# A change to a kernel

A Trainium2 kernel in raw Bass. Each change is traced through the code before it is run; then its result is given, and at the end why.

## The inputs

The reference program's inputs, by name, type and shape:

~~~text
L0_attn_x: float32 [8, 512, 512]
L0_attn_W_DQ: float32 [128, 512]
L0_attn_W_UQ: float32 [2048, 128]
L0_attn_W_QR: float32 [1024, 128]
L0_attn_W_DKV: float32 [128, 512]
L0_attn_W_UK: float32 [2048, 128]
L0_attn_W_UV: float32 [2048, 128]
L0_attn_W_KR: float32 [64, 512]
L0_attn_W_O: float32 [512, 2048]
L0_ffn_gate_w: float32 [8, 512]
L0_ffn_W: float32 [512, 512]
L0_ffn_atoms: float32 [64, 4096]
L0_ffn_expert_atom_weights: float32 [8, 64]
L0_ffn_importance: float32 [8, 4096]
L0_ffn_mask_idx: int32 [4096]
L0_c: float32 [8, 512]
L0_wmod: float32 [512, 3072]
~~~

## The kernel

This version passes the check below. Parts that the changes do not touch are left out, as marked.

~~~python
from contextlib import ExitStack
import concourse.bass as bass
from concourse import mybir
F32 = mybir.dt.float32
F32R = mybir.dt.float32r
I32 = mybir.dt.int32
U32 = mybir.dt.uint32
ALU = mybir.AluOpType
ACT = mybir.ActivationFunctionType
AX = mybir.AxisListType
B, S, D = 8, 512, 512
H, DH, DR, L = 16, 128, 64, 128
P = 128
NT = S // P
KT = D // P
E, NS, NA = 8, 4096, 64
ST = NS // P
NPAIR = H // 2
SCALE = float(DH + DR) ** -0.5
CLIP = 80.0
EPS = 1e-5
COL_BITS = D.bit_length() - 1
SCAT_B = ST // B
GROUPS = [[(0, 0)], [(1, 0), (3, S - P)], [(2, 0)]]
GCOLS = [S, S, S - 2 * P]
GOFF = [0, S, 2 * S]
# ... lines 27 to 32 stand in the diff
    count = [0]
    def link(ins):
        count[0] += 1
        ins.then_inc(semaphore, 1)
        eng.wait_ge(semaphore, base + (count[0] + 1))
        if apart:
            apart(eng)
    return link
def build(nc, x, wd, wuq, wuk, wuv, wqr, wo, gate, w, atoms, eaw, imp, idx_col, idx_row, c, wmod, consts, out):
    ctx = ExitStack()
    with ctx:
# ... lines 44 to 50 left out
        table_d = nc.dram_tensor("table_d", [D * D + P, E], F32, kind="Internal").ap()
# ... lines 52 to 58 left out
        ow = take(2 * H * D).rearrange("p (s h n) -> p s h n", s=2, h=H)
# ... lines 60 to 65 left out
        attn = take(4 * S).rearrange("p (j s n) -> p j s n", j=2, s=2)
# ... lines 67 to 77 left out
        ones = con[:, 2 * S + 3 * P + 9:2 * S + 4 * P + 9]
        work = sb("work", [P, 3 * NT * D])
        xres, xin, acc = (work[:, n * NT * D:(n + 1) * NT * D].rearrange("p (t n) -> p t n", t=NT) for n in range(3))
# ... lines 81 to 86 left out
        ck32, krot = small[:, 0:S], small[:, S:2 * S]
        qrot, h1t, zeros = tmp[:, 0, :], [tmp[:, 0, :], tmp[:, 1, :]], tmp[:, 1, S // 2:]
        wmb = [a.rearrange("p (k n) -> p k n", k=KT) for a in (work[:, 0:NT * D], small[:, 0:NT * D])]
        esum = tmp[:, 2, :]
        eq = tmp[:, 2, :].rearrange("p (u a n) -> p u a n", u=2, a=2)
# ... lines 92 to 95 left out
        cT = grow[:, 0:4 * KT * B].rearrange("p (a k b) -> p a k b", a=4, k=KT)
        went = grow[:, 4 * KT * B:4 * KT * B + ST * E].rearrange("p (t e) -> p t e", e=E)
        st6 = sb("st6", [P, NT, 6])
        mv = sb("mv", [P, NT, 2])
        rstd = sb("rstd", [P, NT])
        rl = sb("rl", [P, 2, NT])
        nr = sb("nr", [P, 3, NT])
        modT = sb("modT", [P, 4, KT, B])
        modb = sb("modb", [P, 4, KT])
# ... lines 105 to 118 left out
        gt = sb("gt", [P, 2, 3, E])
        lg = sb("lg", [P, 2, E])
        atoms_sb = work[0:NA, 0:NS // 2]
        sig = clipped[:, 0:3 * ST * E].rearrange("p (a t e) -> p a t e", a=3, e=E)
# ... lines 123 to 139 stand in the diff
            eng.sem_inc(s["passed"], 1)
        w_slot = [sem(f"head_w_in{n}") for n in range(2)]
        mod_slot = [sem(f"mod_in{n}") for n in range(2)]
        raw_slot = [sem(f"raw_in{n}") for n in range(2)]
# ... lines 144 to 152 left out
        wmod_t = wmod.rearrange("(k p) (g n) -> g p k n", p=P, g=6)
        wuq_t, wuk_t, wuv_t = (a.rearrange("(h d) l -> h d l", d=DH) for a in (wuq, wuk, wuv))
        wo_t = wo.rearrange("(h d) n -> h d n", d=DH)
        table_k = table_d[0:D * D, :].rearrange("(k p r) e -> k p (r e)", k=KT, p=P)
# ... lines 157 to 164 left out
        def _(sp):
            sp.dma_start(con[:, :], consts).then_inc(s["con_in"], 16)
            for name in counters:
                sp.sem_inc(s[name], 1 + free.get(name, 0))
# ... lines 169 to 175 left out
            sp.dma_start(cT[:, 0, :, :], c.rearrange("(k p) b -> p k b", p=P)).then_inc(s["c_in"], 16)
            sp.dma_start(gate_sb[:, :, :], gate.rearrange("(k p) e -> p k e", p=P)).then_inc(s["g_in"], 16)
            need(sp, "at_mm", 1)
            sp.dma_start(atoms_sb, atoms[:, NS // 2:NS]).then_inc(s["at_in"], 16)
            need(sp, "at_mm", 2)
            for g in range(6):
                if g == 1:
# ... lines 183 to 189 stand in the diff
                for n, src in enumerate((wuq_t, wuk_t, wuv_t)):
                    sp.dma_start(rawf[:, u, n * L:(n + 1) * L], src[h]).then_inc(raw_slot[u], 16)
                sp.dma_start(rawf[:, u, 3 * L:3 * L + D], wo_t[h]).then_inc(raw_slot[u], 16)
                sp.dma_start(rawf[:, u, 3 * L + D:4 * L + D], wqr[h]).then_inc(raw_slot[u], 16)
# ... lines 194 to 217 left out
            def load_tokens(b):
                sp.dma_start(xin, x_t[b]).then_inc(s["x_in"], 16)
            def load_residual(b):
                sp.dma_start(xres, x_t[b]).then_inc(s["xr_in"], 16)
                sp.dma_start(grow[:, :], gates_d[b, 0:D].partition_broadcast(P)).then_inc(s["ga_in"], 16)
# ... lines 223 to 254 left out
            for slot in range(2):
                sp.wait_ge(w_slot[slot], 16 * (B * NPAIR + 1))
            sp.dma_start(wrows, w_half).then_inc(s["w_in"], 16)
            sp.wait_ge(s["scat"], 16 * ST)
# ... lines 259 to 271 left out
            with sp.Fori(0, B - 1) as b:
                need(sp, "y", b * NT)
                sp.dma_start(grow[:, :], gates_d[b, D:2 * D].partition_broadcast(P)).then_inc(s["gb_in"], 16)
                for n in range(NT):
                    outputs(b, b * NT + n, n, True)
            sp.dma_start(grow[:, :], gates_d[B - 1, D:2 * D].partition_broadcast(P)).then_inc(s["gb_in"], 16)
# ... lines 278 to 282 left out
        def _(pool):
            pool.memset(zeros, 0.0).then_inc(s["zero_set"], 1)
            pool.wait_ge(s["zero_out"], 16 * (KT + 1))
            need(pool, "dest", 1)
            pool.wait_ge(s["gates_out"], 16)
            def low_rope(head, parity):
                need(pool, "qr_hi", head + 1)
                pool.tensor_tensor(qs[:, parity, 3, :], qrot, qs[:, parity, 2, :].bitcast(F32), ALU.subtract).then_inc(s["qr_lo"], 1)
            for t in range(NT):
                pool.memset(acc[:, t, :], 0.0).then_inc(s["acc0"], 1)
            def scatter(n):
                pool.tensor_copy(dcur[:, :], dest[:, bass.ds(n, 1)]).then_inc(s["cur"], 1)
                pool.tensor_copy(wcur[:, 0, :], went2[:, bass.ds(n, 1), :]).then_inc(s["cur"], 1)
                need(pool, "cur", n * 2 + 2)
                apart(pool)
                pool.indirect_dma_start(table_d, bass.IndirectOffsetOnAxis(ap=dcur[:, 0:1], axis=0), wcur[:, 0, :], None,
                                        compute_op=ALU.add).then_inc(s["scat"], 16)
            def scattered(n):
                pool.wait_ge(s["scat"], n * 16 + 16)
                apart(pool)
            def residual(b, some, more):
                if some[0] == 0:
# ... lines 305 to 311 stand in the diff
                    if more:
# ... lines 313 to 318 stand in the diff
                apart(pool)
                pool.tensor_copy(esum[:, 0:P], expo[:, 0:P]).then_inc(s["esum_step"], 1)
            def sum_rest(h):
                need(pool, "e32", h * 3 + 2)
                pool.tensor_tensor(esum[:, P:S], expo[:, P:S], expo[:, S:2 * S - P], ALU.add).then_inc(s["esum_step"], 1)
                need(pool, "esum_step", h * 3 + 2)
                pool.tensor_tensor(esum[:, 3 * P:S], esum[:, 3 * P:S], expo[:, 2 * S - P:2 * S], ALU.add).then_inc(s["esum_step"], 1)
                need(pool, "esum_step", h * 3 + 3)
                need(pool, "e32", h * 3 + 3)
                pool.tensor_tensor(esum[:, 2 * P:S], esum[:, 2 * P:S], expo[:, 2 * S:PCOLS], ALU.add).then_inc(s["esum"], 1)
            def step(h, parity, q=True):
                if q:
# ... lines 331 to 345 stand in the diff
                    low_rope(h + (n + 1), 1 - n)
                    sum_first(h + n)
                    if b is not None:
                        residual(b, (n * 2,), True)
# ... lines 350 to 378 stand in the diff
                for u in range(2):
                    act.wait_ge(raw_slot[u], m * 80 + 80)
                    act.wait_ge(set_slot[u], m * 16 + 1)
                    copy(wstage[:, u, 2, :], rawf[:, u, 3 * L + D:4 * L + D], "set_hi")
# ... lines 383 to 385 left out
                    act.activation(ow[:, 0, m * 2 + u, :], setB[u], ACT.Copy).then_inc(s["set_hi"], 1)
            def high_query(head, parity):
                need(act, "q_mm", head + 1)
                copy(qs[:, parity, 0, :], QP, "q_hi")
                need(act, "qr_t", head + 1)
                copy(qs[:, parity, 2, :], qrot, "qr_hi")
            def exps(head, parity, g):
                cols = slice(GOFF[g], GOFF[g] + GCOLS[g])
                need(act, "s_clip", head * 3 + (g + 1))
                act.activation(prob[:, parity, 0, cols], clipped[:, cols], ACT.Exp, scale=SCALE).then_inc(s["e_hi"], 1)
# ... lines 396 to 400 left out
            def high_token(b, k):
# ... lines 402 to 407 left out
                act.activation(h1t[k % 2], [QP, RP][k % 2], ACT.Identity,
                               bias=modb[:, 0, k:k + 1], scale=modb[:, 1, k:k + 1]).then_inc(s["h1_ev"], 1)
                need(act, "h1_ev", b * KT + (k + 1))
                copy(h1r[:, 0, k, :], h1t[k % 2], "h1_hi")
            def latents(b, h):
                need(act, "cq_mm", b + 1)
                copy(cq[:, 0, :], QP, "cq_hi")
                need(act, "ck_mm", b + 1)
                copy(ckT[:, 0, :], RP, "ck_hi")
                if h is not None:
                    need(act, "e_lo", h * 3)
# ... lines 419 to 424 stand in the diff
                act.activation(ck[:, 0, :, :], SC[2].rearrange("p (t n) -> p t n", t=NT), ACT.Copy).then_inc(s["ckt_hi"], 1)
            def step(h, parity, q=True, v=True, e=True, tokens=None):
                if q:
                    high_query(h + 1, 1 - parity)
                for g in range(3):
                    if e:
                        exps(h, parity, g)
                    if tokens is not None:
                        high_token(tokens, g)
                if tokens is not None:
                    high_token(tokens, 3)
                if v:
                    high_attn(h - 1, 1 - parity)
            def heads(b, tokens):
                step(b * H + 1, 1)
                with act.Fori(1, NPAIR - 1) as p:
                    h = b * H + p * 2
                    step(h, 0)
                    step(h + 1, 1)
                step(b * H + (H - 2), 0)
                step(b * H + (H - 1), 1, q=False, tokens=tokens)
# ... lines 446 to 457 stand in the diff
            with act.Fori(0, KT) as k:
                for n in range(4):
                    need(act, "ew_f", k * 4 + (n + 1))
                    act.activation(ew[:, 0, k, :, n * QD:(n + 1) * QD], tab[n].rearrange("p n e -> p e n"),
                                   ACT.Copy).then_inc(s["ew_hi"], 1)
            def modulate(t, u):
                need(act, "tr2", t + 1)
                for k in range(KT):
                    act.activation(hT[:, u, k, :], ps[:, 6, k * P:(k + 1) * P], ACT.Identity,
                                   bias=modb[:, 2, k:k + 1], scale=modb[:, 3, k:k + 1]).then_inc(s["h_ev"], 1)
# ... lines 468 to 481 left out
        def _(pe):
            def split3(o, wgt, act_, first=True, last=True):
                pe.matmul(o, wgt(0), act_(0), start=first, stop=False)
                pe.matmul(o, wgt(1), act_(0), start=False, stop=False)
                return pe.matmul(o, wgt(0), act_(1), start=False, stop=last)
            pe.wait_ge(s["con_in"], 16)
            need(pe, "sm", 2)
            pe.transpose(VP[0:NA, 0:E], smx[:, 2, :], ident[0:E, 0:E]).then_inc(s["sm_tr"], 1)
            need(pe, "smT_ev", 1)
            for half in range(2):
                pe.wait_ge(s["at_in"], 16 * (half + 1))
                for n in range(ST // 2):
                    t = half * (ST // 2) + n
# ... lines 495 to 516 stand in the diff
                for u in range(2):
                    pe.wait_ge(raw_slot[u], m * 80 + 80)
                    need(pe, "set_hi", m * 6 + u * 3)
                    need(pe, "set_lo", m * 6 + u * 3)
                    pe.matmul(setA[u], rawf[:, u, 0:L], rawf[:, u, L:2 * L], start=True, stop=True).then_inc(s["setA"], 1)
                    pe.matmul(setB[u], rawf[:, u, 2 * L:3 * L], rawf[:, u, 3 * L:3 * L + D], start=True, stop=True).then_inc(s["setB"], 1)
# ... lines 523 to 526 left out
            def queries(head, parity, nw):
                pe.wait_ge(w_slot[parity], nw * 16 + 16)
                need(pe, "q_hi", head)
                need(pe, "q_lo", head)
                split3(QP, lambda i: hw[:, parity, i, :], lambda i: cq[:, i, :]).then_inc(s["q_mm"], 1)
                need(pe, "qr_t", head)
                split3(RP, lambda i: hw[:, parity, 2 + i, :], lambda i: cq[:, i, :]).then_inc(s["qr_mm"], 1)
            def scores(head, parity, g):
                if g == 0:
                    need(pe, "q_lo", head + 1)
                    need(pe, "qr_lo", head + 1)
                need(pe, "s_clip", head * 3)
                for i, c0 in GROUPS[g]:
                    n = S - i * P
                    o = SC[g][:, c0:c0 + n]
                    keys = slice(i * P, (i + 1) * P)
                    split3(o, lambda k: ckT[:, k, keys], lambda k: qs[:, parity, k, i * P:S], last=False)
                    mm = split3(o, lambda k: kr[:, k, keys], lambda k: qs[:, parity, 2 + k, i * P:S], first=False)
                mm.then_inc(s["s_mm"], 1)
            def values(head, parity):
                need(pe, "a_lo", head)
                for n, (g, i, c0) in enumerate(PE_ORDER):
                    if n != 2:
                        need(pe, "e_lo", head * 3 + (g + 1))
                    cols = slice(GOFF[g] + c0, GOFF[g] + c0 + S - i * P)
                    mm = split3(VP[:, i * P:S], lambda k: ck[:, k, i, :], lambda k: prob[:, parity, k, cols], first=(n == 0), last=(n == 3))
                mm.then_inc(s["pv_mm"], 1)
# ... lines 554 to 567 stand in the diff
                    need(pe, "h1_ev", b * KT + (k - 1))
                for t in range(NT):
                    mm = pe.transpose([QP, RP][k % 2][:, t * P:(t + 1) * P], xin[:, t, k * P:(k + 1) * P], ident)
                mm.then_inc(s["tr"], 1)
            def down(bank, g, done):
                for k in range(KT):
                    mm = split3(bank, lambda i: wdr[:, i, k, g, :], lambda i: h1r[:, i, k, :], first=(k == 0), last=(k == KT - 1))
                mm.then_inc(s[done], 1)
            def latents(b, h):
# ... lines 577 to 586 left out
                if h is not None:
                    values(h - 1, 1)
                out(2)
                if h is not None:
# ... lines 591 to 604 stand in the diff
                if first is not None:
                    need(pe, "kr_lo", first + 1)
                    need(pe, "ckt_lo", first + 1)
                if v:
                    columns_of_sums(v[0])
                for g in range(3):
                    if sc:
                        scores(h, parity, g)
                    if tokens is not None:
# ... lines 614 to 623 stand in the diff
                h = b * H
                step(h + 1, 1, nw=b * NPAIR + 1, v=(h, 0))
                with pe.Fori(1, NPAIR - 1) as p:
                    h = b * H + p * 2
                    pair = b * NPAIR + p
                    step(h, 0, nw=pair, v=(h - 1, 1), o=(h - 2, 0, p * 2 - 2))
                    step(h + 1, 1, nw=pair + 1, v=(h, 0), o=(h - 1, 1, p * 2 - 1))
                h = b * H + (H - 2)
                step(h, 0, nw=b * NPAIR + (NPAIR - 1), v=(h - 1, 1), o=(h - 2, 0, H - 4))
                step(h + 1, 1, v=(h, 0), o=(h - 1, 1, H - 3), tokens=tokens)
# ... lines 634 to 646 stand in the diff
            step(None, 0, v=(h - 1, 1), o=(h - 2, 0, H - 2), sc=False)
            step(None, 1, o=(h - 1, 1, H - 1), sc=False)
            need(pe, "ew_lo", KT * 4 + 4)
            need(pe, "ew_hi", KT * 4)
            pe.wait_ge(s["g_in"], 16)
            def transposes(t, u):
                need(pe, "xnorm2", t + 1)
                need(pe, "h_ev", t * KT)
                for k in range(KT):
                    mm = pe.transpose(ps[:, 6, k * P:(k + 1) * P], xnt[u][:, k * P:(k + 1) * P], ident)
                mm.then_inc(s["tr2"], 1)
            def logits(t, u):
                need(pe, "h_lo", t + 1)
                need(pe, "gates", t)
                for k in range(KT):
                    mm = pe.matmul(ps[:, 7, 0:E], hT[:, u, k, :], gate_sb[:, k, :], start=(k == 0), stop=(k == KT - 1))
                mm.then_inc(s["lg_mm"], 1)
            def experts(t, u, some):
                for e in some:
                    need(pe, "e_acc", t * E + (e + 1))
                    for k in range(KT):
                        mm = split3(ps[:, e % 4, :], lambda i: hTr[:, u, i, k, :], lambda i: ew[:, i, k, e, :],
                                    first=(k == 0), last=(k == KT - 1))
                    mm.then_inc(s["e_mm"], 1)
# ... lines 671 to 686 left out
        def _(dve):
# ... lines 688 to 690 left out
            V.tensor_copy(onesr, ones).then_inc(s["ones_r"], 1)
            dve.wait_ge(s["eaw_in"], 16)
            link(V.tensor_reduce(sms[:, 2:3], smx[:, 0, :], AX.X, ALU.max))
            V.tensor_scalar(sms[:, 0:1], sms[:, 2:3], -1.0, None, ALU.mult).then_inc(s["sm"], 1)
            need(dve, "sm_e", 1)
            link(V.reciprocal(sms[:, 3:4], sms[:, 1:2]))
            V.tensor_scalar(smx[:, 2, :], smx[:, 1, :], sms[:, 3:4], None, ALU.mult).then_inc(s["sm"], 1)
            need(dve, "sm_tr", 1)
            V.tensor_copy(smT[:, :], VP[0:NA, 0:E]).then_inc(s["smT_ev"], 1)
            need(dve, "imp_e", 1)
            link(V.tensor_scalar(sig[:, 2, :, :], sig[:, 1, :, :], 1.0, None, ALU.add))
# ... lines 702 to 707 stand in the diff
            link(V.tensor_tensor(sidx[:, 3, :], sidx[:, 1, :], sidx[:, 2, :], ALU.bitwise_or))
            link(V.tensor_copy(sidf[:, 0, :], sidx[:, 3, :]))
            link(V.tensor_copy(sidf[:, 1, :], sidx[:, 0, :]))
            dve.wait_ge(s["rows_in"], 16)
            with dve.Fori(0, ST // 2) as m:
                need(dve, "eq_mm", m * 2)
                need(dve, "later", m * 2)
                for u in range(2):
                    here = rows[:, bass.ds((m * 2 + u) * P, P)]
                    col = sidf[:, 1, bass.ds(m * 2 + u, 1)]
                    V.tensor_scalar(eq[:, u, 0, :], here, col, None, ALU.is_equal).then_inc(s["eq"], 1)
                    V.scalar_tensor_tensor(out=eq[:, u, 1, :], in0=here, scalar=col, in1=later, op0=ALU.is_equal, op1=ALU.mult,
                                           accum_out=sidf[:, 2, bass.ds(m * 2 + u, 1)]).then_inc(s["later"], 1)
# ... lines 721 to 723 left out
            for u in range(2):
                link(V.tensor_copy(w2[:, u], SC[1 + u][:, 0:ST // 2 * E].rearrange("p (m e) -> p m e", e=E)))
            link(V.tensor_scalar(sidf[:, 3, :], sidf[:, 2, :], 0.0, None, ALU.is_gt))
            link(V.tensor_scalar(sidf[:, 2, :], sidf[:, 0, :], trash, None, ALU.subtract))
# ... lines 728 to 737 stand in the diff
                link(V.tensor_scalar(modT[:, n], mt[:, n], 1.0 if n % 2 else 0.0, None, ALU.add))
            for n, bank in enumerate((QP, RP)):
                row, aux = mrow[:, n * D:(n + 1) * D], mrow2[:, n * D:(n + 1) * D]
                link(V.tensor_scalar(row, bank[0:B, :], 0.0, 2.0, ALU.is_ge, ALU.mult))
                link(V.tensor_scalar(row, row, 1.0, None, ALU.subtract))
                link(V.tensor_tensor(aux, bank[0:B, :], row, ALU.mult))
                V.scalar_tensor_tensor(out=row, in0=aux, scalar=0.25, in1=row, op0=ALU.max, op1=ALU.mult).then_inc(s["row_ev"], 1)
            need(dve, "wd_hi", 1)
            V.tensor_tensor(wdr[:, 1].rearrange("p k g n -> p (k g n)"), wdraw.rearrange("p k g n -> p (k g n)"), wdr[:, 0].bitcast(F32).rearrange("p k g n -> p (k g n)"), ALU.subtract).then_inc(s["wd_lo"], 1)
            with dve.Fori(0, H // 2) as m:
                for u in range(2):
                    h = m * 2 + u
                    need(dve, "set_hi", h * 3 + 4)
                    V.tensor_tensor(wstage[:, u, 3, :], rawf[:, u, 3 * L + D:4 * L + D], wstage[:, u, 2, :].bitcast(F32), ALU.subtract).then_inc(s["set_lo"], 1)
                    need(dve, "set_hi", h * 3 + 5)
                    V.tensor_tensor(wstage[:, u, 1, :], setA[u], wstage[:, u, 0, :].bitcast(F32), ALU.subtract).then_inc(s["set_lo"], 1)
                    need(dve, "set_hi", h * 3 + 6)
# ... lines 755 to 769 stand in the diff
                V.tensor_tensor(qrot, RP, cosin, ALU.mult).then_inc(s["qr_t"], 1)
            def low_query(head, parity):
                need(dve, "q_hi", head + 1)
                V.tensor_tensor(qs[:, parity, 1, :], QP, qs[:, parity, 0, :].bitcast(F32), ALU.subtract).then_inc(s["q_lo"], 1)
            def clip(head, g):
# ... lines 775 to 777 left out
                for i, c0 in GROUPS[g]:
                    n = S - i * P
                    ins = V.scalar_tensor_tensor(out=clipped[:, GOFF[g] + c0:GOFF[g] + c0 + n], in0=SC[g][:, c0:c0 + n], scalar=-CLIP,
                                                 in1=bound[:, 0:n], op0=ALU.max, op1=ALU.min)
                ins.then_inc(s["s_clip"], 1)
            def low_prob(head, parity, g):
                cols = slice(GOFF[g], GOFF[g] + GCOLS[g])
                need(dve, "e32", head * 3 + (g + 1))
                V.tensor_tensor(prob[:, parity, 1, cols], expo[:, cols], prob[:, parity, 0, cols].bitcast(F32), ALU.subtract).then_inc(s["e_lo"], 1)
            def low_attn(head, j):
                need(dve, "a_hi", head + 1)
# ... lines 789 to 811 stand in the diff
            def latents(b, h):
                def out(t):
# ... lines 814 to 820 stand in the diff
                out(0)
                need(dve, "ck32", b + 1)
                V.tensor_tensor(ckT[:, 1, :], RP, ckT[:, 0, :].bitcast(F32), ALU.subtract).then_inc(s["ck_lo"], 1)
                out(1)
                if h is not None:
                    low_attn(h - 1, 1)
                out(2)
# ... lines 828 to 833 stand in the diff
                V.tensor_tensor(ck[:, 1].rearrange("p t n -> p (t n)"), SC[2], ck[:, 0].bitcast(F32).rearrange("p t n -> p (t n)"), ALU.subtract).then_inc(s["ckt_lo"], 1)
            def step(h, parity, q=True, sc=True, v=None, o=None, tokens=None):
                if q:
# ... lines 837 to 843 stand in the diff
                    if sc:
                        clip(h, g)
                    if o:
                        add_out(*o, g)
                    if tokens is not None and g:
                        low_token(tokens, g - 1)
                if sc:
                    low_prob(h, parity, 0)
                    low_prob(h, parity, 1)
                if tokens is not None:
# ... lines 854 to 870 stand in the diff
                with dve.Fori(1, NPAIR - 1) as p:
                    h = b * H + p * 2
                    step(h, 0, v=(h - 1, 1), o=(h - 2, 0))
                    step(h + 1, 1, v=(h, 0), o=(h - 1, 1))
# ... lines 875 to 895 stand in the diff
            step(None, 0, q=False, sc=False, v=(h - 1, 1), o=(h - 2, 0))
            step(None, 1, q=False, sc=False, o=(h - 1, 1))
            dve.wait_ge(s["w_in"], 16)
            with dve.Fori(0, KT) as k:
                def add_dense(n):
                    dve.wait_ge(tab_slot[n], k * 16 + 16)
                    wr = wrows[:, k, n * QD:(n + 1) * QD].rearrange("p (n e) -> p n e", e=1).broadcast_to([P, QD, E])
                    V.tensor_tensor(tab[n], tab[n], wr, ALU.add).then_inc(s["ew_f"], 1)
                def low_weights(n):
                    need(dve, "ew_hi", k * 4 + (n + 1))
                    high, low = (ew[:, i, k, :, n * QD:(n + 1) * QD] for i in range(2))
                    V.tensor_tensor(low, tab[n].rearrange("p n e -> p e n"), high.bitcast(F32), ALU.subtract).then_inc(s["ew_lo"], 1)
# ... lines 908 to 916 left out
            def statistics(b, t, n):
# ... lines 918 to 923 left out
                V.tensor_scalar(xnt[u], xt[n], mv[:, u, 0:1], rstd[:, u:u + 1], ALU.subtract, ALU.mult).then_inc(s["xnorm2"], 1)
            def low_tokens(t, u):
                need(dve, "h_hi", t + 1)
                V.tensor_tensor(hTr[:, u, 1], hT[:, u], hTr[:, u, 0].bitcast(F32), ALU.subtract).then_inc(s["h_lo"], 1)
            def top_two(t, u):
# ... lines 929 to 932 left out
                V.tensor_scalar(gw[:, u, 0:1], top[:, u, 1:2], top[:, u, 0:1], None, ALU.subtract).then_inc(s["lg_d"], 1)
                link(V.max_index(topi[:, u, :], top[:, u, :], lg[:, u, :]))
                link(V.tensor_copy(topf[:, u, :], topi[:, u, :]))
            def gates_of(t, u):
# ... lines 937 to 943 left out
                V.tensor_tensor(gt[:, u, 2, :], gt[:, u, 0, :], gt[:, u, 1, :], ALU.add).then_inc(s["gates"], 1)
            def add_experts(t, u, some):
                for e in some:
                    need(dve, "e_mm", t * E + (e + 1))
                    if e == 0:
                        need(dve, "gates", t + 1)
                        V.tensor_scalar(accE[u], ps[:, 0, :], gt[:, u, 2, 0:1], None, ALU.mult).then_inc(s["e_acc"], 1)
                    else:
                        need(dve, "e_acc", t * E + (e + 4))
                        V.scalar_tensor_tensor(out=accE[u], in0=ps[:, e % 4, :], scalar=gt[:, u, 2, e:e + 1], in1=accE[u],
                                               op0=ALU.mult, op1=ALU.add).then_inc(s["e_acc"], 1)
            def token_tile(b, n, b_next, more):
                t, u = b * NT + n, n % 2
                n_next = (n + 1) % NT
                if more:
                    if n_next == 0:
                        V.tensor_copy(modb[:, :, :], modT[:, :, :, b_next]).then_inc(s["modb2"], 1)
# ... lines 961 to 978 left out
                V.tensor_tensor(yt[n], accE[u], xt[n], ALU.add).then_inc(s["y"], 1)
# ... lines 980 to 1031 left out
~~~

## The check

Each version is built for the chip and then run in the instruction-level simulator with its race detector on. The run must end, and the outputs must be finite and agree with the reference within bounds. A version can fail by a data race, a semaphore race, a deadlock, NaN or inf, wrong values, a read of memory that it has not written, or a refusal by the build. The simulator fills memory that was never written with NaN and refuses most reads of bytes that still belong to an earlier tile.

## Change 1, to the kernel above

~~~diff
--- before.py
+++ after.py
@@ -27,6 +27,7 @@
 PCOLS = sum(GCOLS)
 PE_ORDER = [(0, 0, 0), (1, 1, 0), (1, 3, S - P), (2, 2, 0)]
 CONS = 4 * P + 9
+MOD_ORDER = (0, 1, 3, 4, 2, 5)
 STEPS = 4
 NEWTON = 3 + 3 * STEPS
 def linker(eng, semaphore, base, apart=None):
@@ -123,17 +124,19 @@
         ps = ctx.enter_context(nc.psum_tensor("ps", [P, 8, S], F32))
         setA, setB = [ps[:, 3, 0:P], ps[:, 0, 0:P]], [ps[:, 4, :], ps[:, 1, :]]
         SC = [ps[:, 0, :], ps[:, 1, :], ps[:, 2, :]]
-        QP, RP, VP, LP, OP = ps[:, 3, :], ps[:, 4, :], ps[:, 5, :], ps[:, 6, :], ps[:, 7, :]
+        QP, RP, VP = ps[:, 3, :], ps[:, 4, :], ps[:, 5, :]
+        OP = [ps[:, 6, :], ps[:, 7, :]]
+        LC = ps[:, 2, 2 * P:2 * P + NT]
         names = """con_in c_in wd_in wd_hi wd_lo g_in silu_e silu modT_mm modT_ev row_mm row_ev gates_out
              setA setB set_hi set_lo
             eaw_in at_in at_mm imp_in imp_e sm_e sm sm_tr smT_ev ent idx_in rows_in eq eq_mm dest zero_set zero_out scat cur later
-            x_in xr_in ga_in modb norm tr h1_ev h1_hi h1_lo cq_mm ck_mm kr_mm cq_hi cq_lo ck_hi ck32 ck_lo ckt_mm ckt_hi ckt_lo kr_t kr_fold kr_hi kr_lo
+            x_in xr_in ga_in modb bn bn_aggr root newton norm tr h1_ev h1_hi h1_lo cq_mm ck_mm kr_mm cq_hi cq_lo ck_hi ck32 ck_lo ckt_mm ckt_hi ckt_lo kr_t kr_fold kr_hi kr_lo
             q_mm qr_mm q_hi q_lo qr_t qr_hi qr_lo s_mm s_clip e32 e_hi e_lo pv_mm esum esum_step lcol rl a_hi a_lo o_mm o_add acc0 x1g x1 x1_out
             ch0 ch1 ch2 w_in ew_f ew_hi ew_lo gb_in modb2 xnorm2 tr2 h_ev h_hi h_lo lg_mm lg_d lg_e gates
             passed gated e_mm e_acc y ones_r""".split()
         s = {n: sem(n) for n in names}
         counters = [n for n in names if not n.endswith(("_in", "_out")) and n not in ("scat", "passed")]
-        free = {"e_acc": 4, "ew_lo": 4, "set_hi": 3, "set_lo": 3}
+        free = {"e_acc": 4, "o_add": 1, "ew_lo": 4, "set_hi": 3, "set_lo": 3}
         def need(eng, name, n):
             eng.wait_ge(s[name], n + 1)
         def apart(eng):
@@ -183,7 +186,7 @@
                     need(sp, "ent", 1)
                 if g > 1:
                     need(sp, "modT_mm", g - 1)
-                sp.dma_start(wmb[g % 2], wmod_t[g]).then_inc(mod_slot[g % 2], 16)
+                sp.dma_start(wmb[g % 2], wmod_t[MOD_ORDER[g]]).then_inc(mod_slot[g % 2], 16)
             need(sp, "modT_mm", 5)
             sp.dma_start(wdraw, wd.rearrange("(k p) g n -> p k g n", p=P)).then_inc(s["wd_in"], 16)
             def head_raw(h, u):
@@ -305,7 +308,7 @@
                     pool.wait_ge(s["ga_in"], b * 16 + 16)
                     pool.wait_ge(s["xr_in"], b * 16 + 16)
                 for t in some:
-                    need(pool, "o_add", b * (H * NT) + (H - 1) * NT + (t + 1))
+                    need(pool, "o_add", b * (H * NT) + (H - 1) * NT + (t + 2))
                     pool.tensor_tensor(acc[:, t, :], acc[:, t, :], grow[:, :], ALU.mult).then_inc(s["x1g"], 1)
                     need(pool, "x1g", b * NT + (t + 1))
                     pool.tensor_tensor(xres[:, t, :], xres[:, t, :], acc[:, t, :], ALU.add).then_inc(s["x1"], 1)
@@ -313,6 +316,18 @@
                         need(pool, "x1", b * NT + (t + 1))
                         apart(pool)
                         pool.memset(acc[:, t, :], 0.0).then_inc(s["acc0"], 1)
+            def newton(b):
+                v, y, a = (nr[:, k, :] for k in range(3))
+                need(pool, "root", b + 1)
+                link = linker(pool, s["newton"], b * (4 * STEPS))
+                for n in range(STEPS):
+                    link(pool.tensor_tensor(a, y, y, ALU.mult))
+                    link(pool.tensor_tensor(a, a, v, ALU.mult))
+                    link(pool.tensor_scalar(a, a, -0.5, 1.5, ALU.mult, ALU.add))
+                    link(pool.tensor_tensor(y if n < STEPS - 1 else rstd[:, :], a, y, ALU.mult))
+            def normalise(b, some):
+                for t in some:
+                    pool.tensor_scalar(xin[:, t, :], xin[:, t, :], mv[:, t, 0:1], rstd[:, t:t + 1], ALU.subtract, ALU.mult).then_inc(s["norm"], 1)
             def sum_first(h):
                 need(pool, "lcol", h)
                 need(pool, "e32", h * 3 + 1)
@@ -331,15 +346,24 @@
                     low_rope(h + 1, 1 - parity)
                 sum_first(h)
                 sum_rest(h)
-            def heads(b):
+            def heads(b, tokens):
                 with pool.Fori(0, SCAT_B - 1) as m:
                     scatter(b * SCAT_B + m)
                     for n in range(4):
                         step(b * H + m * 4 + (n + 2), n % 2)
                     scattered(b * SCAT_B + m)
                 scatter(b * SCAT_B + (SCAT_B - 1))
-                step(b * H + (H - 2), 0)
-                step(b * H + (H - 1), 1, q=False)
+                if tokens is not None:
+                    newton(tokens)
+                h = b * H + (H - 2)
+                low_rope(h + 1, 1)
+                sum_first(h)
+                if tokens is not None:
+                    normalise(tokens, range(0, 2))
+                sum_rest(h)
+                if tokens is not None:
+                    normalise(tokens, range(2, NT))
+                step(h + 1, 1, q=False)
                 scattered(b * SCAT_B + (SCAT_B - 1))
             def first_heads(h, b):
                 for n in range(2):
@@ -350,29 +374,32 @@
                     sum_rest(h + n)
                     if b is not None:
                         residual(b, (n * 2 + 1,), True)
+            newton(0)
+            normalise(0, range(NT))
             low_rope(0, 0)
             first_heads(0, None)
             with pool.Fori(0, B - 1) as b:
-                heads(b)
+                heads(b, b + 1)
                 low_rope(b * H + H, 0)
                 first_heads(b * H + H, b)
-            heads(B - 1)
+            heads(B - 1, None)
             residual(B - 1, range(NT), False)
         @block.scalar
         def _(act):
             def copy(dst, src, done):
                 act.activation(dst, src, ACT.Copy).then_inc(s[done], 1)
-            need(act, "zero_set", 1)
-            for k in range(KT):
-                act.dma_start(table_k[k].rearrange("p (r n) -> p r n", n=S // 2),
-                              zeros.rearrange("p (r n) -> p r n", r=1).broadcast_to([P, 2 * E, S // 2])).then_inc(s["zero_out"], 16)
-            act.dma_start(table_d[D * D:D * D + P, :], zeros[:, 0:E]).then_inc(s["zero_out"], 16)
             need(act, "sm", 1)
             act.activation(smx[:, 1, :], smx[:, 0, :], ACT.Exp, bias=sms[:, 0:1], accum_out=sms[:, 1:2]).then_inc(s["sm_e"], 1)
             act.wait_ge(s["imp_in"], 16)
             act.activation(sig[:, 1, :, :], sig[:, 0, :, :], ACT.Exp, scale=-1.0).then_inc(s["imp_e"], 1)
             act.wait_ge(s["c_in"], 16)
             act.activation(cT[:, 1, :, :], cT[:, 0, :, :], ACT.Exp, scale=-1.0).then_inc(s["silu_e"], 1)
+            need(act, "zero_set", 1)
+            need(act, "ent", 1)
+            for k in range(KT):
+                act.dma_start(table_k[k].rearrange("p (r n) -> p r n", n=S // 2),
+                              zeros.rearrange("p (r n) -> p r n", r=1).broadcast_to([P, 2 * E, S // 2])).then_inc(s["zero_out"], 16)
+            act.dma_start(table_d[D * D:D * D + P, :], zeros[:, 0:E]).then_inc(s["zero_out"], 16)
             act.wait_ge(s["wd_in"], 16)
             copy(wdr[:, 0], wdraw, "wd_hi")
             with act.Fori(0, H // 2) as m:
@@ -419,6 +446,7 @@
                 copy(ck32, RP, "ck32")
                 if h is not None:
                     high_attn(h - 1, 1)
+                high_query(b * H, 0)
                 need(act, "kr_fold", b + 1)
                 copy(kr[:, 0, :], SC[1], "kr_hi")
                 need(act, "ckt_mm", b + 1)
@@ -446,12 +474,10 @@
             for k in range(KT):
                 high_token(0, k)
             latents(0, None)
-            high_query(0, 0)
             step(0, 0, v=False)
             with act.Fori(0, B - 1) as b:
                 heads(b, b + 1)
                 latents(b + 1, b * H + H)
-                high_query(b * H + H, 0)
                 step(b * H + H, 0, v=False)
             heads(B - 1, None)
             high_attn(B * H - 1, 1)
@@ -495,22 +521,23 @@
                     mm = pe.matmul(SC[0][:, t * E:(t + 1) * E], atoms_sb[:, n * P:(n + 1) * P], smT[:, :], start=True, stop=True)
                 mm.then_inc(s["at_mm"], 1)
             need(pe, "ent", 1)
-            with pe.Fori(0, ST // 2) as m:
+            need(pe, "silu", 1)
+            for m in range(ST // 2):
                 for u in range(2):
                     need(pe, "eq", m * 2 + (u + 1))
-                    pe.matmul(SC[1 + u][:, bass.ds(m * E, E)], eq[:, u, 0, :], went[:, m * 2 + u, :], start=True, stop=True).then_inc(s["eq_mm"], 1)
-            need(pe, "silu", 1)
-            for g in range(6):
-                pe.wait_ge(mod_slot[g % 2], 16 * (g // 2 + 1))
-                if g in (2, 5):
-                    for k in range(KT):
-                        mm = pe.matmul((QP, RP)[g // 3][0:B, :], cT[:, 3, k, :], wmb[g % 2][:, k, :], start=(k == 0), stop=(k == KT - 1))
-                else:
-                    n = g if g < 2 else g - 1
-                    for m in range(KT):
-                        for k in range(KT):
-                            mm = pe.matmul(VP[:, (n * KT + m) * B:(n * KT + m + 1) * B], wmb[g % 2][:, k, m * P:(m + 1) * P], cT[:, 3, k, :],
-                                           start=(k == 0), stop=(k == KT - 1))
+                    pe.matmul(SC[1 + u][:, m * E:(m + 1) * E], eq[:, u, 0, :], went[:, m * 2 + u, :], start=True, stop=True).then_inc(s["eq_mm"], 1)
+                g, n = m // KT, m % KT
+                if n == 0:
+                    pe.wait_ge(mod_slot[g % 2], 16 * (g // 2 + 1))
+                for k in range(KT):
+                    mm = pe.matmul(VP[:, (g * KT + n) * B:(g * KT + n + 1) * B], wmb[g % 2][:, k, n * P:(n + 1) * P], cT[:, 3, k, :],
+                                   start=(k == 0), stop=(k == KT - 1))
+                if n == KT - 1:
+                    mm.then_inc(s["modT_mm"], 1)
+            for g in range(2):
+                pe.wait_ge(mod_slot[g], 48)
+                for k in range(KT):
+                    mm = pe.matmul((QP, RP)[g][0:B, :], cT[:, 3, k, :], wmb[g][:, k, :], start=(k == 0), stop=(k == KT - 1))
                 mm.then_inc(s["modT_mm"], 1)
             need(pe, "row_ev", 2)
             with pe.Fori(0, H // 2) as m:
@@ -554,14 +581,15 @@
             def columns_of_sums(head):
                 need(pe, "esum", head + 1)
                 need(pe, "rl", head)
+                need(pe, "s_clip", head * 3 + 3)
                 for t in range(NT):
-                    mm = pe.matmul(LP[:, t:t + 1], esum[:, t * P:(t + 1) * P], ones[:, 0:1], start=True, stop=True)
+                    mm = pe.matmul(LC[:, t:t + 1], esum[:, t * P:(t + 1) * P], ones[:, 0:1], start=True, stop=True)
                 mm.then_inc(s["lcol"], 1)
             def project(head, j, place, t):
                 if t == 0:
                     need(pe, "a_lo", head + 1)
                 need(pe, "o_add", head * NT + t)
-                split3(OP, lambda k: attn[:, j, k, t * P:(t + 1) * P], lambda k: ow[:, k, place, :]).then_inc(s["o_mm"], 1)
+                split3(OP[t % 2], lambda k: attn[:, j, k, t * P:(t + 1) * P], lambda k: ow[:, k, place, :]).then_inc(s["o_mm"], 1)
             def transpose_tokens(b, k):
                 need(pe, "norm", b * NT + NT)
                 if k >= 2:
@@ -591,14 +619,15 @@
                     need(pe, "s_clip", h * 3)
                 down(SC[0], 2, "kr_mm")
                 out(3)
+                need(pe, "cq_lo", b + 1)
+                need(pe, "ck_lo", b + 1)
+                queries(b * H, 0, b * NPAIR)
                 need(pe, "kr_t", b + 1)
                 pe.matmul(SC[1], fold, krot, start=True, stop=True).then_inc(s["kr_fold"], 1)
                 need(pe, "ck32", b + 1)
                 for t in range(NT):
                     mm = pe.transpose(SC[2][:, t * P:(t + 1) * P], ck32[:, t * P:(t + 1) * P], ident)
                 mm.then_inc(s["ckt_mm"], 1)
-                need(pe, "cq_lo", b + 1)
-                need(pe, "ck_lo", b + 1)
             def step(h, parity, nw=None, v=None, o=None, sc=True, tokens=None, first=None):
                 if nw is not None:
                     queries(h + 1, 1 - parity, nw)
@@ -614,10 +643,10 @@
                         transpose_tokens(tokens, g)
                     if o:
                         project(*o, g)
+                if tokens is not None:
+                    transpose_tokens(tokens, 3)
                 if v:
                     values(*v)
-                if tokens is not None:
-                    transpose_tokens(tokens, 3)
                 if o:
                     project(*o, 3)
             def heads(b, tokens):
@@ -634,13 +663,11 @@
             for k in range(KT):
                 transpose_tokens(0, k)
             latents(0, None)
-            queries(0, 0, 0)
             step(0, 0, nw=0, first=0)
             with pe.Fori(0, B - 1) as b:
                 heads(b, b + 1)
                 h = b * H + H
                 latents(b + 1, h)
-                queries(h, 0, b * NPAIR + NPAIR)
                 step(h, 0, nw=b * NPAIR + NPAIR, first=b + 1, o=(h - 1, 1, H - 1))
             heads(B - 1, None)
             h = B * H
@@ -702,6 +729,10 @@
             link(V.reciprocal(sig[:, 1, :, :], sig[:, 2, :, :]))
             need(dve, "at_mm", 2)
             V.tensor_tensor(went[:, :, :].rearrange("p t e -> p (t e)"), SC[0][:, 0:ST * E], sig[:, 1, :, :].rearrange("p t e -> p (t e)"), ALU.mult).then_inc(s["ent"], 1)
+            need(dve, "silu_e", 1)
+            link(V.tensor_scalar(cT[:, 2, :, :], cT[:, 1, :, :], 1.0, None, ALU.add))
+            link(V.reciprocal(cT[:, 1, :, :], cT[:, 2, :, :]))
+            V.tensor_tensor(cT[:, 3, :, :], cT[:, 0, :, :], cT[:, 1, :, :], ALU.mult).then_inc(s["silu"], 1)
             dve.wait_ge(s["idx_in"], 16)
             link(V.tensor_scalar(sidx[:, 1, :], sidx[:, 0, :], D - 1, COL_BITS, ALU.bitwise_and, ALU.logical_shift_left))
             link(V.tensor_scalar(sidx[:, 2, :], sidx[:, 0, :], COL_BITS, None, ALU.logical_shift_right))
@@ -728,10 +759,6 @@
             link(V.tensor_tensor(sidf[:, 4, :], sidf[:, 2, :], sidf[:, 3, :], ALU.mult))
             link(V.tensor_tensor(sidf[:, 3, :], sidf[:, 0, :], sidf[:, 4, :], ALU.subtract))
             V.tensor_copy(dest[:, :], sidf[:, 3, :]).then_inc(s["dest"], 1)
-            need(dve, "silu_e", 1)
-            link(V.tensor_scalar(cT[:, 2, :, :], cT[:, 1, :, :], 1.0, None, ALU.add))
-            link(V.reciprocal(cT[:, 1, :, :], cT[:, 2, :, :]))
-            V.tensor_tensor(cT[:, 3, :, :], cT[:, 0, :, :], cT[:, 1, :, :], ALU.mult).then_inc(s["silu"], 1)
             need(dve, "modT_mm", 6)
             mt = VP[:, 0:4 * KT * B].rearrange("p (g k b) -> p g k b", g=4, k=KT)
             for n in range(4):
@@ -755,15 +782,22 @@
                     V.tensor_tensor(ow[:, 1, h, :], setB[u], ow[:, 0, h, :].bitcast(F32), ALU.subtract).then_inc(s["set_lo"], 1)
             def inverse_root(link, t0, n):
                 v, y, a = (nr[:, k, t0:t0 + n] for k in range(3))
-                bits = nr.bitcast(I32)
-                link(V.tensor_scalar(v, mv[:, t0:t0 + n, 1], EPS, None, ALU.add))
-                link(V.tensor_scalar(bits[:, 2, t0:t0 + n], bits[:, 0, t0:t0 + n], 1, None, ALU.logical_shift_right))
-                link(V.tensor_scalar(bits[:, 1, t0:t0 + n], bits[:, 2, t0:t0 + n], -1.0, float(0x5F3759DF), ALU.mult, ALU.add))
+                first_root(link, t0, n, None)
                 for step in range(STEPS):
                     link(V.scalar_tensor_tensor(out=a, in0=y, scalar=-0.5, in1=y, op0=ALU.mult, op1=ALU.mult))
                     link(V.tensor_tensor(a, a, v, ALU.mult))
                     link(V.scalar_tensor_tensor(out=y if step < STEPS - 1 else rstd[:, t0:t0 + n], in0=a, scalar=1.5, in1=y,
                                                 op0=ALU.add, op1=ALU.mult))
+            def first_root(link, t0, n, done):
+                v = nr[:, 0, t0:t0 + n]
+                bits = nr.bitcast(I32)
+                link(V.tensor_scalar(v, mv[:, t0:t0 + n, 1], EPS, None, ALU.add))
+                link(V.tensor_scalar(bits[:, 2, t0:t0 + n], bits[:, 0, t0:t0 + n], 1, None, ALU.logical_shift_right))
+                ins = V.tensor_scalar(bits[:, 1, t0:t0 + n], bits[:, 2, t0:t0 + n], -1.0, float(0x5F3759DF), ALU.mult, ALU.add)
+                if done:
+                    ins.then_inc(s[done], 1)
+                else:
+                    link(ins)
             def rotate(head):
                 need(dve, "qr_mm", head + 1)
                 need(dve, "qr_lo", head)
@@ -789,23 +823,27 @@
                 V.tensor_tensor(attn[:, j, 1, :], VP, attn[:, j, 0, :].bitcast(F32), ALU.subtract).then_inc(s["a_lo"], 1)
             def inverse_sums(head, parity):
                 need(dve, "lcol", head + 1)
-                V.reciprocal(rl[:, parity, :], LP[:, 0:NT]).then_inc(s["rl"], 1)
+                V.reciprocal(rl[:, parity, :], LC).then_inc(s["rl"], 1)
             def add_out(head, parity, t):
                 need(dve, "o_mm", head * NT + (t + 1))
                 if t == 0:
                     need(dve, "rl", head + 1)
-                V.scalar_tensor_tensor(out=acc[:, t, :], in0=OP, scalar=rl[:, parity, t:t + 1], in1=acc[:, t, :],
+                V.scalar_tensor_tensor(out=acc[:, t, :], in0=OP[t % 2], scalar=rl[:, parity, t:t + 1], in1=acc[:, t, :],
                                        op0=ALU.mult, op1=ALU.add).then_inc(s["o_add"], 1)
-            def normalise(b):
+            def statistics_of(b):
                 link = linker(dve, s["ch1"], b * K1, apart)
                 V.tensor_copy(modb[:, :, :], modT[:, :, :, b]).then_inc(s["modb"], 1)
                 dve.wait_ge(s["x_in"], b * 16 + 16)
                 for t in range(NT):
-                    link(V.bn_stats(st6[:, t, :], xin[:, t, :]))
-                    link(V.bn_aggr(mv[:, t, :], st6[:, t, :]))
-                inverse_root(link, 0, NT)
+                    V.bn_stats(st6[:, t, :], xin[:, t, :]).then_inc(s["bn"], 1)
                 for t in range(NT):
-                    V.tensor_scalar(xin[:, t, :], xin[:, t, :], mv[:, t, 0:1], rstd[:, t:t + 1], ALU.subtract, ALU.mult).then_inc(s["norm"], 1)
+                    need(dve, "bn", b * NT + (t + 1))
+                    apart(dve)
+                    ins = V.bn_aggr(mv[:, t, :], st6[:, t, :])
+                    if t < NT - 1:
+                        ins.then_inc(s["bn_aggr"], 1)
+                link(ins)
+                first_root(link, 0, NT, "root")
             def low_token(b, k):
                 need(dve, "h1_hi", b * KT + (k + 1))
                 V.tensor_tensor(h1r[:, 1, k, :], h1t[k % 2], h1r[:, 0, k, :].bitcast(F32), ALU.subtract).then_inc(s["h1_lo"], 1)
@@ -814,7 +852,7 @@
                     if h is not None:
                         add_out(h - 2, 0, t)
                 if h is not None:
-                    need(dve, "o_add", (h - 2) * NT)
+                    need(dve, "o_add", (h - 2) * NT + 1)
                     inverse_sums(h - 1, 1)
                 need(dve, "cq_hi", b + 1)
                 V.tensor_tensor(cq[:, 1, :], QP, cq[:, 0, :].bitcast(F32), ALU.subtract).then_inc(s["cq_lo"], 1)
@@ -828,6 +866,8 @@
                 need(dve, "kr_mm", b + 1)
                 V.tensor_tensor(krot, SC[0], cosin, ALU.mult).then_inc(s["kr_t"], 1)
                 out(3)
+                rotate(b * H)
+                low_query(b * H, 0)
                 need(dve, "kr_hi", b + 1)
                 V.tensor_tensor(kr[:, 1, :], SC[1], kr[:, 0, :].bitcast(F32), ALU.subtract).then_inc(s["kr_lo"], 1)
                 need(dve, "ckt_hi", b + 1)
@@ -837,7 +877,7 @@
                     rotate(h + 1)
                     low_query(h + 1, 1 - parity)
                 if v and o:
-                    need(dve, "o_add", o[0] * NT)
+                    need(dve, "o_add", o[0] * NT + 1)
                 if v:
                     inverse_sums(*v)
                 for g in range(3):
@@ -854,17 +894,17 @@
                     low_token(tokens, 2)
                 if o:
                     add_out(*o, 3)
+                if tokens is not None:
+                    low_token(tokens, 3)
                 if sc:
                     low_prob(h, parity, 2)
-                if tokens is not None:
-                    low_token(tokens, 3)
                 if v:
                     low_attn(*v)
             def heads(b, tokens):
                 h = b * H
                 step(h + 1, 1, v=(h, 0))
                 if tokens is not None:
-                    normalise(tokens)
+                    statistics_of(tokens)
                 need(dve, "acc0", b * NT + NT)
                 if not isinstance(b, int):
                     apart(dve)
@@ -875,21 +915,17 @@
                 h = b * H + (H - 2)
                 step(h, 0, v=(h - 1, 1), o=(h - 2, 0))
                 step(h + 1, 1, q=False, v=(h, 0), o=(h - 1, 1), tokens=tokens)
-            K1 = 2 * NT + NEWTON
+            K1 = 3
             dve.wait_ge(s["zero_out"], 16 * (KT + 1))
-            normalise(0)
+            statistics_of(0)
             for k in range(KT):
                 low_token(0, k)
             latents(0, None)
-            rotate(0)
-            low_query(0, 0)
             step(0, 0)
             with dve.Fori(0, B - 1) as b:
                 heads(b, b + 1)
                 h = b * H + H
                 latents(b + 1, h)
-                rotate(h)
-                low_query(h, 0)
                 step(h, 0, o=(h - 1, 1))
             heads(B - 1, None)
             h = B * H
~~~

### Trace

1. Inventory, in diff order.
   - `MOD_ORDER` reorders the six modulation slabs.
   - LP leaves bank 6. `OP` becomes banks 6 and 7. `LC` is bank 2, columns 256..259.
   - New semaphores: bn, bn_aggr, root, newton. `o_add` gains one free count.
   - SP loads `wmod_t[MOD_ORDER[g]]`. `residual` waits t+2.
   - Pool gains `newton` and `normalise`, placed at the start and in the H-2 head.
   - ACT issues its zero DMAs later, behind `ent`. `high_query(b*H)` moves into `latents`.
   - PE mixes the eq and modulation matmuls in one static loop. `columns_of_sums` writes `LC`, `project` alternates banks, `queries(b*H)` moves into `latents`, and transpose 3 precedes `values`.
   - DVE computes silu earlier, splits out `first_root`, reads `LC`, renames `normalise` to `statistics_of` with K1 = 3, moves rotate/low_query into `latents`, and runs `low_token` 3 earlier.

2. Modulation order. PE takes g = m//4 = 0..3 for m = 0..15, so slabs 0,1,3,4 go to VP columns (g*4+n)*8, up to column 127. The last two slabs, 2 and 5, go to QP and RP. The waits are mod_slot 16,16,32,32, then 48,48, against three loads per slot. SP load 2 waits for one modT_mm and load 5 for four. The sixth increment matches `need(dve, "modT_mm", 6)`. The counts fit.

3. Does the mixed loop deadlock on silu? DVE computes silu after `ent` and before the eq loop. It needs `silu_e`, which ACT issues before its new wait on `ent`. The `ent` path needs `imp_e`, also earlier on ACT. The DVE eq loop waits `eq_mm` m*2, and PE supplies two per trip. Load 1 needs `ent`, which is already done. No cycle appears. Every eq group is one complete start/stop matmul, and the VP groups are finished one after another, so no open accumulation is cleared.

4. Zero DMAs. Pool sets `zeros` first. `dve.wait_ge(s["zero_out"], 16 * (KT + 1))` precedes `statistics_of(0)`, and Pool has its own wait before scattering. The later use of `tmp[:,1]` remains ordered.

5. `o_add` now starts at 2. `project(head,t)` requires value head*4+t+1, hence head*4+t-1 completed additions. At t=0 the previous head's t=2 is done (addition head*4-1), which frees bank 6. At t=1 its t=3 is done, which frees bank 7. At t=2 this head's t=0 is done. `residual` with t+2 requires the intended addition for t itself. The two DVE waits with +1 still require head*4 additions. These shifts balance.

6. Pool newton. The semaphore starts at 1. Batch 0 links wait for 2..17 and batch 1 (base 16) for 18..33. Sixteen links equal 4*STEPS. `root` is incremented by the last instruction of `first_root`, after its own links, so `v` and `y` are ready. DVE's ch1 gets three increments per batch: the last `bn_aggr`, then two in `first_root`. Earlier aggregates are older on DVE's strict FIFO. SBUF elementwise operands are legal for Pool, and no PSUM is used there. The final link waits before `normalise` reads `rstd`. `transpose_tokens` waits `norm` b*4+4, supplied during the H-2 head. Nothing blocks.

7. Moved head query. PE waits `cq_lo` and `ck_lo` before QP/RP are overwritten; DVE's `ck_lo` also follows ACT's `ck32` read. ACT's query needs q_mm and qr_t, and DVE's `rotate` follows `kr_t`. PE issues queries before waiting `kr_t`, and DVE has issued `kr_t` before it waits `qr_mm`. The key fold follows. No circular wait.

8. Token order. ACT issues `high_token(3)` before `high_attn`, so PE's transpose 3 before `values` does not make ACT wait on `values`. DVE performs `low_token` 3 after `add_out` 3. PE's `project` 3 comes after `values`, which needs `e_lo` for group 2 of the previous head, already past on DVE. Can `values` block? It needs `a_lo` of the head before, also from an earlier step. This closes.

9. `LC` shares bank 2 with SC[2]. GCOLS[2] is 256, so bytes are disjoint: scores fill columns 0..255 and sums fill 256..259. Before the sum matmuls, `need(pe, "s_clip", head * 3 + 3)` waits for all clips of that head, so this PE write is kept from DVE's clip read.

10. Is the opposite side ordered: DVE's LC read against PE's next group-2 scores? Take PE step h=4, v=(3,1), o=(2,0). `columns_of_sums(3)` waits s_clip value 13 and increments lcol. PE continues with `scores(4,0)`, `project(2,t=0)`, `scores(4,1)`, `project(2,t=1)`, `scores(4,2)`. DVE, after lcol, runs `V.reciprocal(rl[:, parity, :], LC)`, preceded by `rotate(5)` and `low_query(5)`.

11. Candidate closers. `scores` waits q_lo and qr_lo for head 4, made in the preceding step, and s_clip head*3 = 12, value 13, the same clips already waited for. `project(2,1)` needs eight additions, meaning heads 0 and 1 only, all before this reciprocal. `need(pe, "rl", head)` in `columns_of_sums(3)` proves the reciprocal of head 2, not 3. The next rl wait comes in step 5, after `scores(4,2)`. The first clip of head 4 follows the reciprocal, but PE waits for it only in step 5.

12. Therefore `scores(4,2)` may write bank 2, all 128 partitions, while DVE reads LC in the same bank and quadrants. The Trainium skill's PSUM page says a TensorE write and VectorE access to one bank × quadrant collide even at disjoint columns, and that synchronisation must be by bank. The first such pair is already in step 1: `scores(1,2)` after `columns_of_sums(0)`, with no rl wait between. Formerly LP had bank 6 to itself, so the rl wait before its next write sufficed.

13. In `latents` the bank-2 transposes wait `kr_t`, which follows `inverse_sums` in DVE order; that site is ordered. The open one is the ordinary step, repeated for nearly every head.

14. Weighing: silu, zero DMAs, `o_add`, newton and moved queries close. The unclosed pair is the LC reciprocal against the same step's group-2 score matmuls. It breaks no byte value, so the likely failure is the race detector reporting a PSUM bank conflict. The remaining doubt is whether the detector judges banks by missing order or only by actual overlap.

Verdict before the run: it fails with a data race (chance of passing: 24 in 100).

### Result

The version failed with a data race.

~~~text
PsumBankConflict: PSUM bank conflict (core 0): PE WRITE(ps) and the earlier DVE READ(ps) both use PSUM bank 2, partitions 0-31, and nothing orders them: the earlier instruction is DVE instruction #184 and engine PE is only synchronized with DVE instructions through #178.
Prior Instruction I-4920 : DVE Reciprocal wait:S[lcol]>=R[DVE_tmp_4917] out=[dt.float32@rl_set:[[8, 128], [1, 4]]] in=[dt.float32@ps_set+1280:[[4096, 128], [1, 4]]]  update:S[rl]++1
Current Instruction I-2325 :  PE Matmult wait:S[s_clip]>=R[PE_tmp_2302] out=[dt.float32@ps_set+1024:[[4096, 128], [1, 256]]] in=[dt.float32r@arena_set+23808:[[32768, 128], [1, 256]], dt.float32r@arena_set+26880:[[32768, 128], [1, 128]]] start_tensor_calc=True stop_tensor_calc=False tile_size=(128, 128) tile_position=(0, 0) 
~~~

## Trying a fix

Steps 10 to 12 found this. DVE #184, I-4920, reads `LC` at ps element 1280; I-2325 writes `SC[2]` at 1024, both in bank 2. PE is synchronized only through #178. The repair needs this head's `rl` before group-2 scores.

~~~diff
--- before.py
+++ after.py
@@ -639,4 +639,6 @@
                 for g in range(3):
                     if sc:
+                        if v and g == 2:
+                            need(pe, "rl", v[0] + 1)
                         scores(h, parity, g)
                     if tokens is not None:
~~~

`rl` starts at 1, so `v[0] + 1` makes PE wait for the reciprocal of head `v[0]`. DVE reaches that reciprocal with `lcol`, the next head's query and older `o_add` counts, all issued before PE's new wait, so no cycle closes. Steps without `v` or `sc` need no wait; the transposes in `latents` follow `kr_t`. The remaining risk is a hidden later fault, perhaps in the moved queries or Pool's normalisation. Chance of passing: 83 in 100.

The patched version passed the check.

The run confirms the cause and the patch in the simulator; the patched version was not run on a chip. The wait cures the fault by ordering the reciprocal of `LC` before the same step's group-2 scores. PE runs in program order, so what it issues after those scores waits too. The try's list leaves out that DVE also waits for `x_in` and `acc0` before head 1's reciprocal. SP's side of `x_in` stands partly in left-out lines, so for that wait the absence of a deadlock rests on the run. Steps without `v` add no wait, and in `latents` the printed `kr_t` wait orders the bank-2 transposes, so no further place needs mending.

## Why change 1 failed

The deciding rule is that of the Trainium skill's PSUM page: engines are ordered by bank and quadrant, not by bytes. By that page a chip is harmed if the accesses overlap in time: `PSUM_COLLISION`, and mostly wrong data for the reader. Whether they overlap was not run.

The trace in hindsight. The verdict was right, and by the real cause. Steps 10 to 12 decided it. They leave out the `a_lo` wait of `project(2,0)`, which is met by head 2's `low_attn` in step 3, before the reciprocal, so the conclusion stands.

Step 14 is false in "It breaks no byte value": the bytes are disjoint, but by the PSUM page a colliding read mostly returns wrong data. The result settles that step's doubt: the detector reports missing order on a shared bank, at disjoint columns.

Step 13 holds for the transposes in `latents`: the patched version adds no `rl` wait there and passed. Its pass also agrees with steps 2 to 8, which closed the other doubts.

To carry over. When a small PSUM result moves into spare columns of a bank that another engine's stream rewrites, check that each reader of either part on another engine than the writer has finished before the next write to any column of that bank in the quadrants it reads. A wait that protected only the small result's own next write may no longer suffice.
